# A change to a kernel

A Trainium2 kernel in raw Bass for eight cores. Each change is traced through the code before it is run; then its result is given, and at the end why.

## The reference

~~~python
import numpy as np
import jax
import jax.numpy as jnp
def _softmax(x, axis=-1):
    return jax.nn.softmax(x, axis=axis)
def _gelu(x):
    return jax.nn.gelu(x, approximate=True)
def _silu(x):
    return jax.nn.silu(x)
def _sigmoid(x):
    return jax.nn.sigmoid(x)
def _layernorm(x, axis=-1, eps=1e-5):
    m = jnp.mean(x, axis=axis, keepdims=True)
    v = jnp.var(x, axis=axis, keepdims=True)
    return (x - m) / jnp.sqrt(v + eps)
def _scatter_add(tgt, idx, src, axis=0):
    return tgt.at[idx].add(src)
def _segment_sum(src, seg, n):
    return jax.ops.segment_sum(src, seg, n)
kernel_name = 'mk_conv_preact_d2_conv_nhwc256_b5a441'
def setup_inputs(seed: int = 0):
    np.random.seed(seed)
    _w = jnp.asarray
    def _rec_inputs():
        import jax
        import jax.numpy as jnp
        _gk = jax.random.key(seed)
        x = -8.268e-05 + 0.9999 * jax.random.normal(jax.random.fold_in(_gk, 1), (16, 112, 112, 256), jnp.float32)
        return x
    x = _rec_inputs()
    def _L0_conv_setup():
        import jax, jax.numpy as jnp
        import numpy as np
        @jax.custom_vjp
        def ste_sign(x):
            return jnp.where(x >= 0, jnp.ones((), x.dtype), -jnp.ones((), x.dtype))
        def _ste_fwd(x):
            return (ste_sign(x), x)
        def _ste_bwd(x, g):
            return (g * (jnp.abs(x) <= 1).astype(g.dtype),)
        ste_sign.defvjp(_ste_fwd, _ste_bwd)
        key = jax.random.key(seed)
        k1, k2 = jax.random.split(key)
        x = jax.random.normal(k1, (16, 112, 112, 256), dtype=jnp.float32)
        kernel = jax.random.normal(k2, (3, 3, 256, 1), dtype=jnp.float32) * 0.1
        return {'x': x, 'kernel': kernel}
    _L0_conv_all = _L0_conv_setup()
    _L0_conv_in = {k: v for k, v in _L0_conv_all.items() if k in ('kernel', )}
    del _L0_conv_all
    def _L1_conv_setup():
        import jax, jax.numpy as jnp
        import numpy as np
        @jax.custom_vjp
        def ste_sign(x):
            return jnp.where(x >= 0, jnp.ones((), x.dtype), -jnp.ones((), x.dtype))
        def _ste_fwd(x):
            return (ste_sign(x), x)
        def _ste_bwd(x, g):
            return (g * (jnp.abs(x) <= 1).astype(g.dtype),)
        ste_sign.defvjp(_ste_fwd, _ste_bwd)
        key = jax.random.key(seed)
        k1, k2 = jax.random.split(key)
        x = jax.random.normal(k1, (16, 112, 112, 256), dtype=jnp.float32)
        kernel = jax.random.normal(k2, (3, 3, 256, 1), dtype=jnp.float32) * 0.1
        return {'x': x, 'kernel': kernel}
    _L1_conv_all = _L1_conv_setup()
    _L1_conv_in = {k: v for k, v in _L1_conv_all.items() if k in ('kernel', )}
    del _L1_conv_all
    return {
        "x": x,
        "L0_conv_kernel": _L0_conv_in["kernel"],
        "L1_conv_kernel": _L1_conv_in["kernel"],
    }
def reference(x, L0_conv_kernel, L1_conv_kernel):
    import jax
    import jax.numpy as jnp
    def _L0_conv_ref(x, kernel):
        import jax, jax.numpy as jnp
        import numpy as np
        @jax.custom_vjp
        def ste_sign(x):
            return jnp.where(x >= 0, jnp.ones((), x.dtype), -jnp.ones((), x.dtype))
        def _ste_fwd(x):
            return (ste_sign(x), x)
        def _ste_bwd(x, g):
            return (g * (jnp.abs(x) <= 1).astype(g.dtype),)
        ste_sign.defvjp(_ste_fwd, _ste_bwd)
        xq = ste_sign(x)
        kq = ste_sign(kernel)
        kh, kw, C, mult = kernel.shape
        rhs = kq.reshape(kh, kw, 1, C * mult)
        out = jax.lax.conv_general_dilated(xq, rhs, window_strides=(1, 1), padding='SAME', feature_group_count=C, dimension_numbers=('NHWC', 'HWIO', 'NHWC'))
        return out
    def _L1_conv_ref(x, kernel):
        import jax, jax.numpy as jnp
        import numpy as np
        @jax.custom_vjp
        def ste_sign(x):
            return jnp.where(x >= 0, jnp.ones((), x.dtype), -jnp.ones((), x.dtype))
        def _ste_fwd(x):
            return (ste_sign(x), x)
        def _ste_bwd(x, g):
            return (g * (jnp.abs(x) <= 1).astype(g.dtype),)
        ste_sign.defvjp(_ste_fwd, _ste_bwd)
        xq = ste_sign(x)
        kq = ste_sign(kernel)
        kh, kw, C, mult = kernel.shape
        rhs = kq.reshape(kh, kw, 1, C * mult)
        out = jax.lax.conv_general_dilated(xq, rhs, window_strides=(1, 1), padding='SAME', feature_group_count=C, dimension_numbers=('NHWC', 'HWIO', 'NHWC'))
        return out
    def _gn(v, G=32, eps=1e-5):
        B_, H_, W_, C_ = v.shape
        g = v.reshape(B_, H_, W_, G, C_ // G)
        m = jnp.mean(g, axis=(1, 2, 4), keepdims=True)
        s = jnp.var(g, axis=(1, 2, 4), keepdims=True)
        return ((g - m) / jnp.sqrt(s + eps)).reshape(v.shape)
    def _ln_c(v, eps=1e-6):
        m = jnp.mean(v, axis=-1, keepdims=True)
        s = jnp.var(v, axis=-1, keepdims=True)
        return (v - m) / jnp.sqrt(s + eps)
    def _ln_t(v, eps=1e-5):
        m = jnp.mean(v, axis=-1, keepdims=True)
        s = jnp.var(v, axis=-1, keepdims=True)
        return (v - m) / jnp.sqrt(s + eps)
    def _to_tokens(v):
        B_, H_, W_, C_ = v.shape
        return v.reshape(B_, H_ * W_, C_)
    def _from_tokens(t, like):
        return t.reshape(like.shape)
    x = x + _L0_conv_ref(_gn(x), L0_conv_kernel)
    x = x + _L1_conv_ref(_gn(x), L1_conv_kernel)
    return x
_drawn_inputs = setup_inputs
def setup_inputs(seed=0):
    import zlib
    import numpy as np
    out = dict(_drawn_inputs(seed))
    spreads = {}
    factors = {}
    for name, (base, spread) in spreads.items():
        noise = np.random.default_rng([zlib.crc32(name.encode()), seed]).standard_normal(out[name].shape)
        drawn = base * np.exp(spread * noise) if base else spread * noise
        out[name] = jnp.asarray(drawn.astype(out[name].dtype))
    for name, factor in factors.items():
        out[name] = (out[name] * factor).astype(out[name].dtype)
    return out
~~~

## The kernel

This version passes the check below. Lines that stand in the diff are not repeated here, as marked.

~~~python
from contextlib import ExitStack
import numpy as np
import concourse.bass as bass
from concourse import mybir
from concourse.bass_utils import run_bass_kernel_spmd
ALU = mybir.AluOpType
ACT = mybir.ActivationFunctionType
F32 = mybir.dt.float32
BF16 = mybir.dt.bfloat16
FP8 = mybir.dt.float8e4
U32 = mybir.dt.uint32
BYTE = mybir.dt.uint8
NCORES = 8
N, H, W, C = 16, 112, 112, 256
GROUP = 8
# ... lines 16 to 42 stand in the diff
MEANS0_AT = MEAN1_AT + PAIR
# ... lines 44 to 98 stand in the diff
        image_sum_ready = sem("image_sum_ready")
        conv_sum_ready = sem("conv_sum_ready")
        own_mean0_ready = sem("own_mean0_ready")
# ... lines 102 to 118 stand in the diff
            j = i % PAIR
            return slots[0:H, i // PAIR % SLOTS, :, j * W:(j + 1) * W]
        def means1_and_carried(p):
            return slots[0:H, p % SLOTS, 0, MEAN1_AT:MEANS0_AT + PAIR]
        def means1(p):
# ... lines 124 to 193 stand in the diff
                        sp.wait_ge(added, HALVES * p + half + 1)
                        store(p, channels_of(half))
# ... lines 196 to 233 stand in the diff
                                     accum_out=image_sum(i)).then_inc(image_sum_ready, 1)
            def sum_conv(i):
                p = i // PAIR
                act.wait_ge(conv0_ready, p + 1)
                if p >= SUMS:
                    act.wait_ge(totals_ready, p - SUMS + 1)
                if i >= RING:
                    act.wait_ge(conv_sum_ready, i - RING + 1)
# ... lines 242 to 263 stand in the diff
            for p in range(PAIRS):
                for j in range(PAIR):
                    sum_conv(p * PAIR + j)
                end = min(summed + 2 * PAIR, (p + 1 + LEAD) * PAIR, ITEMS)
                for i in range(summed, end):
# ... lines 269 to 291 stand in the diff
            dve.wait_ge(tap_sums_ready, 2)
# ... lines 293 to 327 stand in the diff
                channels = channels_of(half)
                for i in range(p * PAIR, (p + 1) * PAIR):
                    nc.vector.scalar_tensor_tensor(sign_of(1, i, channels), slot_of(i)[:, channels, :], mean1_of(i),
                                                   item(i)[:, channels, :], ALU.add, ALU.is_le).then_inc(sign1_ready, 1)
            def add(p, half):
                dve.wait_ge(conv1_ready, HALVES * p + half + 1)
                channels = channels_of(half)
                where = pair(p)[:, :, channels, :]
                taken = slots[0:H, p % SLOTS, channels, 0:PAIR * W].rearrange("h c (j w) -> h j c w", j=PAIR)
                nc.vector.tensor_tensor(where, where, taken, ALU.subtract).then_inc(added, 1)
            for i in range(SLOTS * PAIR):
                sign0(i)
            for p in range(PAIRS):
                take_means(p)
# ... lines 342 to 352 stand in the diff
                for _ in range(count):
                    nc.tensor.matmul(slots[:, SLOTS - 1, GROUP - 1, 0:M], idle[:, :], idle[:, :], start=True, stop=True,
# ... lines 355 to 363 stand in the diff
                    where, what = means1_and_carried(p), pair_sums[:, p % SUMS, :]
                else:
# ... lines 366 to 397 stand in the diff
            pe.wait_ge(constants_set, CONSTANTS)
            bring_own_mean0(0)
# ... lines 400 to 430 stand in the diff
~~~

## The check

Each version is built for the chip and then run in the instruction-level simulator with its race detector on. The run must end, and the outputs must be finite and agree with the reference within bounds. A version can fail by a data race, a semaphore race, a deadlock, NaN or inf, wrong values, a read of memory that it has not written, or a refusal by the build. The simulator fills memory that was never written with NaN and refuses most reads of bytes that still belong to an earlier tile. The race detector takes semaphore waits and drains, with what follows from them, as order. Queue order serves between TensorE's matmuls and transposes, except in the row-tile case below; on another engine it does not order a compute instruction's write after an earlier compute instruction's read, whatever the distance. It also counts as data races, when nothing orders them, two engines on one PSUM bank and 32-partition quadrant, reads included; two matmuls from different row tiles of one tiling mode into one bank and quadrant; and two Pool instructions in which different Q7 cores both read or both write the same 16 partitions, the cores being counted from each operand's start partition. A wait on an engine's compute instruction covers its earlier compute instructions. Most reads of SBUF or PSUM bytes last written under another tensor's name are refused, padding included.

## Change 1, to the kernel above

~~~diff
--- before.py
+++ after.py
@@ -16,27 +16,24 @@
 CC = C // NCORES
 GROUPS = CC // GROUP
 ITEMS = GROUPS * N
-BLOCK = 4
-BLOCKS = ITEMS // BLOCK
 LAYERS = 2
 TAPS = 3
 M = 128
 PITCH = H + 1
 BAND_ROW = TAPS * PITCH
-CHANNEL_BANDS = LAYERS * BAND_ROW
-GAP = M - PITCH + 1
-FIRST_BANDS = GROUP * CHANNEL_BANDS
-OTHERS_AT = FIRST_BANDS + GAP
-BANDS = CC * CHANNEL_BANDS + GAP
-BAND_W = BANDS + GAP
-ROW_W = M + BANDS + M
-BAND_ROWS = CC * LAYERS
-FIRST_ROWS = GROUP * LAYERS
+GROUP_ROWS = GROUP * LAYERS
+GROUP_BANDS = GROUP_ROWS * BAND_ROW
+REGION = GROUP_BANDS + M - PITCH + 1
+ROW_W = M + REGION
+BAND_RING = 2
 COPIES = 28
-BUFFERS = 7
 PAIR = 2
 PAIRS = ITEMS // PAIR
-BLOCK_PAIRS = BLOCK // PAIR
+GROUP_PAIRS = N // PAIR
+BUFFERS = 15
+FETCHED = 8
+SINGLE_PAIRS = 3
+SINGLE = SINGLE_PAIRS * PAIR
 SLOTS = 2
 SLOT_PITCH = 256
 MEAN1_AT = PAIR * W
@@ -44,55 +41,57 @@
 HALVES = 2
 HALF = GROUP // HALVES
 BANK_CHANNELS = 512 // SLOT_PITCH
-SINGLE_BLOCKS = 3
-SINGLE = SINGLE_BLOCKS * BLOCK
 LEAD = 4
-BEFORE_ROWS = 2
-BEFORE_BANDS = 4
-BEFORE_OTHERS = 8
-WARM_UP = (40, 14, 4)
+PLACE_PAIR, STORE_ROWS_PAIR, LOAD_BANDS_PAIR = 0, 1, 3
+WARM_UP = (50, 14, 4)
 RING = 2
 SUMS = 8
 HALVED = 1
-CONSTANTS = 7
+CONSTANTS = 9
+FIRST_FILLS = 2
 DMA = 16
+STEEP = 2.0 ** 127
+def twice(half_word):
+    return float(np.array([half_word << 16 | half_word], np.uint32).view(np.float32)[0])
 def sign_conv_kernel(nc, x, k, out):
-    band_rows = nc.dram_tensor("band_rows", [COPIES, ROW_W], BYTE, kind="Internal").ap()
+    band_rows = nc.dram_tensor("band_rows", [COPIES, GROUPS, ROW_W], BYTE, kind="Internal").ap()
     with ExitStack() as ctx:
         def sb(name, shape, dt):
             return ctx.enter_context(nc.sbuf_tensor(name, shape, dt))
         def sem(name):
             return ctx.enter_context(nc.semaphore(name))
-        blocks = sb("blocks", [H, BUFFERS, BLOCK, GROUP, W], F32)
-        bands = sb("bands", [H + 1, BAND_W], FP8)
+        pairs = sb("pairs", [H, BUFFERS, PAIR, GROUP, W], F32)
+        bands = sb("bands", [H + 1, BAND_RING, REGION], FP8)
         signs = [sb(f"signs{layer}", [H + 1, RING, GROUP, PAIR, W + 2], BF16) for layer in range(LAYERS)]
         unread = [sb(f"unread{layer}", [H, RING, GROUP, W], BF16) for layer in range(LAYERS)]
         pair_sums = sb("pair_sums", [H, SUMS, 2 * PAIR], F32)
         means = sb("means", [H, SLOTS, 2 * PAIR], F32)
+        minus_means0 = sb("minus_means0", [H, SLOTS, PAIR], F32)
         conv_sums = sb("conv_sums", [H, SUMS, PAIR], F32)
         compared = sb("compared", [H, GROUP, W], BF16)
+        steep = sb("steep", [H, GROUP, W], BF16)
         averager = sb("averager", [H, H], F32)
         idle = sb("idle", [H, M], BF16)
-        taps = sb("taps", [BAND_ROWS, TAPS, TAPS], F32)
-        tap_rows = sb("tap_rows", [BAND_ROWS, BAND_ROW + 1], FP8)
-        zeros = sb("zeros", [COPIES, M], FP8)
-        tap_sums = sb("tap_sums", [BAND_ROWS, 3, TAPS], F32)
-        sum_rows = sb("sum_rows", [BAND_ROWS, BAND_ROW + 1], FP8)
+        probe = sb("probe", [H, 1], BF16)
+        row_taps = sb("row_taps", [COPIES, GROUPS, GROUP_ROWS, TAPS, TAPS], F32)
+        rows = sb("rows", [COPIES, ROW_W], FP8)
+        taps = sb("taps", [GROUPS * GROUP_ROWS, TAPS, TAPS], F32)
+        tap_sums = sb("tap_sums", [GROUPS * GROUP_ROWS, 3, TAPS], F32)
+        sum_rows = sb("sum_rows", [GROUPS * GROUP_ROWS, BAND_ROW + 1], FP8)
         slots = ctx.enter_context(nc.psum_tensor("slots", [M, SLOTS, GROUP, SLOT_PITCH], F32))
+        idle_set = sem("idle_set")
+        rows_cleared = sem("rows_cleared")
+        constants_set = sem("constants_set")
+        first_ones_set = sem("first_ones_set")
+        row_taps_loaded = sem("row_taps_loaded")
+        row_taps_signed = sem("row_taps_signed")
+        taps_placed = sem("taps_placed")
         taps_loaded = sem("taps_loaded")
-        idle_set = sem("idle_set")
-        zeros_set = sem("zeros_set")
         taps_signed = sem("taps_signed")
-        taps_placed = sem("taps_placed")
         tap_sums_ready = sem("tap_sums_ready")
         sum_rows_ready = sem("sum_rows_ready")
-        first_rows_stored = sem("first_rows_stored")
-        other_rows_stored = sem("other_rows_stored")
-        first_bands = sem("first_bands")
-        other_bands = sem("other_bands")
-        first_sums = sem("first_sums")
-        other_sums = sem("other_sums")
-        constants_set = sem("constants_set")
+        rows_stored = sem("rows_stored")
+        bands_loaded = [sem(f"bands_loaded{g}") for g in range(GROUPS)]
         first_loaded = [sem(f"first_loaded{i}") for i in range(SINGLE)]
         loaded = [sem(f"loaded{b}") for b in range(BUFFERS)]
         stored = [sem(f"stored{b}") for b in range(BUFFERS)]
@@ -102,17 +101,19 @@
         totals_ready = sem("totals_ready")
         means_ready = sem("means_ready")
         means_taken = sem("means_taken")
+        minus_means_ready = sem("minus_means_ready")
         compared_ready = sem("compared_ready")
+        steep_ready = sem("steep_ready")
+        first_sign0_ready = sem("first_sign0_ready")
         sign0_ready = sem("sign0_ready")
         conv0_ready = sem("conv0_ready")
         sign1_ready = sem("sign1_ready")
         conv1_ready = sem("conv1_ready")
         added = sem("added")
         def pair(p):
-            b, q = divmod(p, BLOCK_PAIRS)
-            return blocks[:, b % BUFFERS, q * PAIR:(q + 1) * PAIR, :, :]
+            return pairs[:, p % BUFFERS, :, :, :]
         def item(i):
-            return pair(i // PAIR)[:, i % PAIR, :, :]
+            return pairs[:, i // PAIR % BUFFERS, i % PAIR, :, :]
         def channels_of(half):
             return slice(half * HALF, (half + 1) * HALF)
         def slot_of(i):
@@ -124,70 +125,61 @@
             return slots[0:H, p % SLOTS, 0, MEAN1_AT:MEANS0_AT]
         def mean1_of(i):
             return means[:, i // PAIR % SLOTS, i % PAIR:i % PAIR + 1]
-        def mean0_of(i):
-            if i < SLOTS * PAIR:
-                return slots[0:H, i // PAIR, i % PAIR * BANK_CHANNELS, MEANS0_AT:MEANS0_AT + 1]
-            return means[:, i // PAIR % SLOTS, PAIR + i % PAIR:PAIR + i % PAIR + 1]
+        def own_mean0(i):
+            return slots[0:H, i // PAIR, i % PAIR * BANK_CHANNELS, MEANS0_AT:MEANS0_AT + 1]
+        def minus_mean0(i):
+            return minus_means0[:, i // PAIR % SLOTS, i % PAIR:i % PAIR + 1]
         def image_sums(p):
             return pair_sums[:, (p - SLOTS) % SUMS, PAIR:2 * PAIR]
         def image_sum(i):
             return image_sums(i // PAIR)[:, i % PAIR:i % PAIR + 1]
-        def by_scalar(i):
-            return SLOTS * PAIR <= i < ITEMS and i % PAIR == 1
-        def scalar_signs(i):
-            return sum(map(by_scalar, range(i)))
         def sign_of(layer, i, channels):
             return signs[layer][0:H, i // PAIR % RING, channels, i % PAIR, 1:W + 1]
         def halved(p):
             return p >= PAIRS - HALVED
-        def store_rows(queue, first, end, at, signal):
-            queue.dma_start(
-                band_rows[:, M + at:M + at + (end - first) * BAND_ROW].rearrange("r (c t) -> c r t", c=end - first),
-                tap_rows[first:end, 0:BAND_ROW].bitcast(BYTE).unsqueeze(1).broadcast_to([end - first, COPIES, BAND_ROW])
-            ).then_inc(signal, DMA)
-        def store_zeros(queue, at, count, signal):
-            queue.dma_start(band_rows[:, at:at + count], zeros[:, 0:count].bitcast(BYTE)).then_inc(signal, DMA)
-        def load_bands(queue, first, end, signal):
-            for h in range(0, H, COPIES):
-                src = bass.AP(band_rows.tensor, M + 1 - h + first, [[ROW_W - 1, COPIES], [1, end - first]])
-                queue.dma_start(bands[h:h + COPIES, first:end].bitcast(BYTE), src).then_inc(signal, DMA)
-        def load_sums(queue, first, end, at, signal):
-            end_at = at + (end - first) * BAND_ROW
-            queue.dma_start(bands[H:H + 1, at:end_at].bitcast(BYTE).rearrange("p (c t) -> p c t", c=end - first),
-                            sum_rows[first:end, 0:BAND_ROW].bitcast(BYTE)).then_inc(signal, DMA)
-            queue.dma_start(bands[H:H + 1, end_at:end_at + GAP].bitcast(BYTE), zeros[0:1, 0:GAP].bitcast(BYTE)
-                            ).then_inc(signal, DMA)
+        def place_taps(g):
+            row = rows[:, M:M + GROUP_BANDS].rearrange("r (c d t) -> r c d t", d=TAPS, t=PITCH)
+            for dy in range(TAPS):
+                nc.vector.tensor_scalar(row[:, :, :, TAPS - 1 - dy], row_taps[:, g, :, dy, :],
+                                        -4.0, None, ALU.mult, saturate=False).then_inc(taps_placed, 1)
+        def load_bands(queue, g, parts):
+            for h in range(parts.start * COPIES, parts.stop * COPIES, COPIES):
+                src = bass.AP(band_rows.tensor, g * ROW_W + M + 1 - h, [[GROUPS * ROW_W - 1, COPIES], [1, REGION - 1]])
+                queue.dma_start(bands[h:h + COPIES, g % BAND_RING, 0:REGION - 1].bitcast(BYTE), src
+                                ).then_inc(bands_loaded[g], DMA)
+        def load_sums(queue, g):
+            queue.dma_start(bands[H:H + 1, g % BAND_RING, 0:GROUP_BANDS].bitcast(BYTE).rearrange("p (c t) -> p c t", c=GROUP_ROWS),
+                            sum_rows[g * GROUP_ROWS:(g + 1) * GROUP_ROWS, 0:BAND_ROW].bitcast(BYTE)
+                            ).then_inc(bands_loaded[g], DMA)
         block = ctx.enter_context(nc.Block())
         @block.sync
         def _(sp):
-            def load(b):
-                if b >= BUFFERS:
-                    sp.wait_ge(stored[b % BUFFERS], b // BUFFERS * BLOCK_PAIRS * DMA)
-                sp.dma_start(blocks[:, b % BUFFERS, :, :, :], x[b]).then_inc(loaded[b % BUFFERS], DMA)
-            def load_first(i):
-                sp.dma_start(item(i), x[i // BLOCK, :, i % BLOCK, :, :]).then_inc(first_loaded[i], DMA)
+            def load_item(i):
+                sp.dma_start(item(i), x[i // PAIR, :, i % PAIR, :, :]).then_inc(first_loaded[i], DMA)
+            def load(p):
+                if p >= BUFFERS:
+                    sp.wait_ge(stored[p % BUFFERS], p // BUFFERS * DMA)
+                sp.dma_start(pair(p), x[p]).then_inc(loaded[p % BUFFERS], DMA)
             def store(p, channels):
-                b, q = divmod(p, BLOCK_PAIRS)
-                sp.dma_start(out[b, :, q * PAIR:(q + 1) * PAIR, channels, :], pair(p)[:, :, channels, :]
-                             ).then_inc(stored[b % BUFFERS], DMA)
-            for i in range(BEFORE_ROWS):
-                load_first(i)
-            sp.wait_ge(first_rows_stored, 3 * DMA)
-            for i in range(BEFORE_ROWS, BEFORE_BANDS):
-                load_first(i)
-            sp.wait_ge(first_bands, H // COPIES * DMA)
-            for i in range(BEFORE_BANDS, BEFORE_OTHERS):
-                load_first(i)
+                sp.dma_start(out[p, :, :, channels, :], pair(p)[:, :, channels, :]).then_inc(stored[p % BUFFERS], DMA)
+            def store_rows(g):
+                sp.wait_ge(taps_placed, TAPS * (g + 1))
+                sp.dma_start(band_rows[:, g, :], rows[:, :].bitcast(BYTE)).then_inc(rows_stored, DMA)
+            sp.dma_start(row_taps[:, :, :, :, :].rearrange("r g c a b -> r (g c a b)"),
+                         bass.AP(k.tensor, 0, [[0, COPIES], [1, GROUPS * GROUP_ROWS * TAPS * TAPS]])
+                         ).then_inc(row_taps_loaded, DMA)
+            load_item(0)
+            store_rows(0)
+            load_item(1)
+            sp.wait_ge(constants_set, CONSTANTS)
+            sp.wait_ge(rows_stored, DMA)
+            load_bands(sp, 0, slice(0, 2))
             sp.wait_ge(sum_rows_ready, 3)
-            load_sums(sp, FIRST_ROWS, BAND_ROWS, OTHERS_AT, other_sums)
-            store_zeros(sp, ROW_W - M, M, other_rows_stored)
-            store_rows(sp, FIRST_ROWS, BAND_ROWS, OTHERS_AT, other_rows_stored)
-            for i in range(BEFORE_OTHERS, SINGLE):
-                load_first(i)
-            sp.wait_ge(other_rows_stored, 2 * DMA)
-            load_bands(sp, OTHERS_AT, BAND_W, other_bands)
-            for b in range(SINGLE_BLOCKS, BUFFERS):
-                load(b)
+            load_sums(sp, 0)
+            for i in range(PAIR, SINGLE):
+                load_item(i)
+            for p in range(SINGLE_PAIRS, FETCHED):
+                load(p)
             for p in range(PAIRS):
                 if halved(p):
                     for half in range(HALVES):
@@ -196,38 +188,69 @@
                 else:
                     sp.wait_ge(added, HALVES * (p + 1))
                     store(p, slice(0, GROUP))
-                b, q = divmod(p, BLOCK_PAIRS)
-                if q == BLOCK_PAIRS - 1 and b >= 1 and b - 1 + BUFFERS < BLOCKS:
-                    load(b - 1 + BUFFERS)
+                if p + FETCHED < PAIRS:
+                    load(p + FETCHED)
+                g = p // GROUP_PAIRS + 1
+                if g < GROUPS and p % GROUP_PAIRS == STORE_ROWS_PAIR:
+                    store_rows(g)
+                if g < GROUPS and p % GROUP_PAIRS == LOAD_BANDS_PAIR:
+                    sp.wait_ge(rows_stored, DMA * (g + 1))
+                    if g >= BAND_RING:
+                        sp.wait_ge(conv1_ready, HALVES * GROUP_PAIRS * (g - 1))
+                    load_bands(sp, g, slice(0, H // COPIES))
+                    load_sums(sp, g)
             for b in range(BUFFERS):
-                sp.wait_ge(stored[b], sum(HALVES if halved(p) else 1 for p in range(PAIRS)
-                                          if p // BLOCK_PAIRS % BUFFERS == b) * DMA)
+                sp.wait_ge(stored[b], sum(HALVES if halved(p) else 1 for p in range(PAIRS) if p % BUFFERS == b) * DMA)
         @block.gpsimd
         def _(pool):
-            nc.gpsimd.memset(signs[0][96:H + 1, :, :, :, :], -1.0).then_inc(constants_set, 1)
-            nc.gpsimd.memset(signs[1][96:H + 1, :, :, :, :], 1.0).then_inc(constants_set, 1)
-            pool.wait_ge(constants_set, 2)
-            for layer, beside in enumerate((-0.5, 0.5)):
-                for edge in (0, W + 1):
-                    nc.gpsimd.memset(signs[layer][0:H, :, :, :, edge:edge + 1], beside).then_inc(constants_set, 1)
-            nc.gpsimd.memset(averager[:, :], 1.0 / (H * W * GROUP)).then_inc(constants_set, 1)
-            for p in range(PAIRS):
+            fills = [(averager[:, :], 1.0 / (H * W * GROUP)),
+                     (bands[96:H + 1, :, GROUP_BANDS:].bitcast(F32), 0.0),
+                     (signs[0][96:H + 1, 1, :, :, :].bitcast(F32), twice(0xBF80))]
+            fills += [(signs[1][96:H + 1, r, :, :, :].bitcast(F32), twice(0x3F80)) for r in range(RING)]
+            fills += [(signs[layer][0:H, :, :, :, edge:edge + 1], beside)
+                      for layer, beside in enumerate((-0.5, 0.5)) for edge in (0, W + 1)]
+            pool.wait_ge(first_ones_set, 1)
+            for count, (where, value) in enumerate(fills):
+                if count == FIRST_FILLS:
+                    pool.wait_ge(taps_placed, TAPS)
+                if count:
+                    pool.wait_ge(constants_set, count)
+                nc.gpsimd.memset(where, value).then_inc(constants_set, 1)
+            def clip0(i):
+                nc.gpsimd.tensor_scalar(sign_of(0, i, slice(0, GROUP)), (compared if i % PAIR else steep)[:, :, :],
+                                        0.0, -1.0, ALU.min, ALU.max).then_inc(sign0_ready, 1)
+            def total(p):
                 pool.wait_ge(conv_sum_ready, PAIR * (p + 1))
                 if p >= SUMS:
                     pool.wait_ge(means_ready, p - SUMS + 1)
                 nc.gpsimd.tensor_tensor(pair_sums[:, p % SUMS, 0:PAIR], image_sums(p), conv_sums[:, p % SUMS, :],
                                         ALU.subtract).then_inc(totals_ready, 1)
+            total(0)
+            for p in range(PAIRS - 1):
+                if p + SLOTS < PAIRS:
+                    even, odd = (p + SLOTS) * PAIR, (p + SLOTS) * PAIR + 1
+                    pool.wait_ge(minus_means_ready, p + 1)
+                    if p:
+                        pool.wait_ge(sign0_ready, PAIR * p)
+                    nc.gpsimd.tensor_scalar(steep[:, :, :], item(even), minus_mean0(even), STEEP,
+                                            ALU.add, ALU.mult).then_inc(steep_ready, 1)
+                    pool.wait_ge(conv0_ready, p + 1)
+                    pool.wait_ge(steep_ready, p + 1)
+                    clip0(even)
+                    pool.wait_ge(compared_ready, p + 1)
+                    clip0(odd)
+                total(p + 1)
         @block.scalar
         def _(act):
             def sum_image(i):
-                b, j = divmod(i, BLOCK)
+                p = i // PAIR
                 if i < SINGLE:
                     act.wait_ge(first_loaded[i], DMA)
-                elif j == 0:
-                    whole = sum(c % BUFFERS == b % BUFFERS for c in range(SINGLE_BLOCKS, b + 1))
-                    act.wait_ge(loaded[b % BUFFERS], whole * DMA)
-                if i // PAIR >= SUMS:
-                    act.wait_ge(totals_ready, i // PAIR - SUMS + 1)
+                elif i % PAIR == 0:
+                    whole = sum(q % BUFFERS == p % BUFFERS for q in range(SINGLE_PAIRS, p + 1))
+                    act.wait_ge(loaded[p % BUFFERS], whole * DMA)
+                if p >= SUMS:
+                    act.wait_ge(totals_ready, p - SUMS + 1)
                 if i >= RING:
                     act.wait_ge(image_sum_ready, i - RING + 1)
                 nc.scalar.activation(unread[0][:, i % RING, :, :], item(i), ACT.Copy,
@@ -242,22 +265,18 @@
                 nc.scalar.activation(unread[1][:, i % RING, :, :], slot_of(i), ACT.Copy,
                                      accum_out=conv_sums[:, p % SUMS, i % PAIR:i % PAIR + 1]).then_inc(conv_sum_ready, 1)
             def compare(i):
-                act.wait_ge(means_taken, i // PAIR - SLOTS + 1)
-                if scalar_signs(i):
-                    act.wait_ge(sign0_ready, max(filter(by_scalar, range(i))) + 1)
-                nc.scalar.activation(compared[:, :, :], item(i), ACT.Sign, bias=mean0_of(i), scale=-1.0
-                                     ).then_inc(compared_ready, 1)
+                p = i // PAIR - SLOTS
+                act.wait_ge(minus_means_ready, p + 1)
+                if p:
+                    act.wait_ge(sign0_ready, PAIR * p)
+                nc.scalar.activation(compared[:, :, :], item(i), ACT.Sign, bias=minus_mean0(i)).then_inc(compared_ready, 1)
             act.dma_start(taps[:, :, :], k.rearrange("c l a b -> (c l) a b")).then_inc(taps_loaded, DMA)
-            act.wait_ge(zeros_set, 2)
-            store_zeros(act, 0, M, first_rows_stored)
-            store_zeros(act, M + FIRST_BANDS, GAP, first_rows_stored)
-            act.wait_ge(taps_placed, TAPS)
-            store_rows(act, 0, FIRST_ROWS, 0, first_rows_stored)
+            act.wait_ge(idle_set, 1)
+            nc.scalar.activation(probe[:, :], idle[:, 0:1], ACT.Sign)
             sum_image(0)
-            act.wait_ge(first_rows_stored, 3 * DMA)
-            load_bands(act, 0, OTHERS_AT - 1, first_bands)
-            act.wait_ge(sum_rows_ready, 3)
-            load_sums(act, 0, FIRST_ROWS, 0, first_sums)
+            act.wait_ge(constants_set, CONSTANTS)
+            act.wait_ge(rows_stored, DMA)
+            load_bands(act, 0, slice(2, 4))
             summed = SLOTS * PAIR
             for i in range(1, summed):
                 sum_image(i)
@@ -269,23 +288,22 @@
                     sum_image(i)
                 summed = end
                 if p + SLOTS < PAIRS:
-                    for i in range((p + SLOTS) * PAIR, (p + SLOTS + 1) * PAIR):
-                        if by_scalar(i):
-                            compare(i)
+                    compare((p + SLOTS) * PAIR + 1)
         @block.vector
         def _(dve):
             nc.vector.memset(idle[:, :].bitcast(U32), 0).then_inc(idle_set, 1)
-            nc.vector.memset(tap_rows[:, :].bitcast(U32), 0).then_inc(zeros_set, 1)
-            nc.vector.memset(zeros[:, :].bitcast(U32), 0).then_inc(zeros_set, 1)
+            nc.vector.memset(rows[:, :].bitcast(U32), 0).then_inc(rows_cleared, 1)
+            nc.vector.memset(signs[0][96:H + 1, 0, :, :, :].bitcast(F32), twice(0xBF80)).then_inc(first_ones_set, 1)
+            dve.wait_ge(row_taps_loaded, DMA)
+            nc.vector.tensor_scalar(row_taps[:, 0, :, :, :], row_taps[:, 0, :, :, :], 0.0, 0.5, ALU.is_ge, ALU.subtract
+                                    ).then_inc(row_taps_signed, 1)
+            dve.wait_ge(rows_cleared, 1)
+            dve.wait_ge(row_taps_signed, 1)
+            place_taps(0)
             dve.wait_ge(taps_loaded, DMA)
             nc.vector.tensor_scalar(taps[:, :, :], taps[:, :, :], 0.0, 0.5,
                                     ALU.is_ge, ALU.subtract).then_inc(taps_signed, 1)
             dve.wait_ge(taps_signed, 1)
-            dve.wait_ge(zeros_set, 2)
-            row = tap_rows[:, 0:BAND_ROW].rearrange("c (d t) -> c d t", d=TAPS)
-            for dy in range(TAPS):
-                nc.vector.tensor_scalar(row[:, :, TAPS - 1 - dy], taps[:, dy, :],
-                                        -4.0, None, ALU.mult, saturate=False).then_inc(taps_placed, 1)
             upper, lower, whole = (tap_sums[:, s, :] for s in range(3))
             nc.vector.tensor_tensor(upper, taps[:, 0, :], taps[:, 1, :], ALU.add).then_inc(tap_sums_ready, 1)
             nc.vector.tensor_tensor(lower, taps[:, 1, :], taps[:, 2, :], ALU.add).then_inc(tap_sums_ready, 1)
@@ -293,35 +311,29 @@
             nc.vector.tensor_tensor(whole, upper, taps[:, 2, :], ALU.add).then_inc(tap_sums_ready, 1)
             dve.wait_ge(tap_sums_ready, 3)
             sums = sum_rows[:, 0:BAND_ROW].rearrange("c (d t) -> c d t", d=TAPS)
-            nc.vector.tensor_scalar(sums, whole.unsqueeze(2).broadcast_to([BAND_ROWS, TAPS, PITCH]),
+            nc.vector.tensor_scalar(sums, whole.unsqueeze(2).broadcast_to([GROUPS * GROUP_ROWS, TAPS, PITCH]),
                                     2.0, None, ALU.mult, saturate=False).then_inc(sum_rows_ready, 1)
             dve.wait_ge(sum_rows_ready, 1)
             nc.vector.tensor_scalar(sums[:, :, 0], lower, 2.0, None, ALU.mult,
                                     saturate=False).then_inc(sum_rows_ready, 1)
             nc.vector.tensor_scalar(sums[:, :, H - 1], upper, 2.0, None, ALU.mult,
                                     saturate=False).then_inc(sum_rows_ready, 1)
+            nc.vector.tensor_scalar(row_taps[:, 1:, :, :, :], row_taps[:, 1:, :, :, :], 0.0, 0.5, ALU.is_ge, ALU.subtract
+                                    ).then_inc(row_taps_signed, 1)
             dve.wait_ge(constants_set, CONSTANTS)
             def sign0(i):
-                p = i // PAIR
-                if p >= RING:
-                    dve.wait_ge(conv0_ready, p - RING + 1)
-                if by_scalar(i):
-                    dve.wait_ge(compared_ready, scalar_signs(i + 1))
-                    nc.vector.tensor_scalar(sign_of(0, i, slice(0, GROUP)), compared[:, :, :], 0.0, 1.0,
-                                            ALU.is_le, ALU.subtract).then_inc(sign0_ready, 1)
-                else:
-                    if p < SLOTS:
-                        dve.wait_ge(own_mean0_ready, i + 1)
-                    else:
-                        dve.wait_ge(means_taken, p - SLOTS + 1)
-                    nc.vector.tensor_scalar(sign_of(0, i, slice(0, GROUP)), item(i), mean0_of(i), 1.0,
-                                            ALU.is_ge, ALU.subtract).then_inc(sign0_ready, 1)
+                dve.wait_ge(own_mean0_ready, i + 1)
+                nc.vector.tensor_scalar(sign_of(0, i, slice(0, GROUP)), item(i), own_mean0(i), 1.0,
+                                        ALU.is_ge, ALU.subtract).then_inc(first_sign0_ready, 1)
             def take_means(p):
                 dve.wait_ge(means_ready, p + 1)
-                taken, brought = means[:, p % SLOTS, :], means1_and_carried(p)
-                if p + SLOTS >= PAIRS:
-                    taken, brought = means[:, p % SLOTS, 0:PAIR], means1(p)
-                nc.vector.tensor_copy(taken, brought).then_inc(means_taken, 1)
+                if p + SLOTS < PAIRS:
+                    carried = means1_and_carried(p)
+                    nc.vector.tensor_copy(means[:, p % SLOTS, :], carried).then_inc(means_taken, 1)
+                    nc.vector.tensor_scalar(minus_means0[:, p % SLOTS, :], carried[:, PAIR:], -1.0, None, ALU.mult
+                                            ).then_inc(minus_means_ready, 1)
+                else:
+                    nc.vector.tensor_copy(means[:, p % SLOTS, 0:PAIR], means1(p)).then_inc(means_taken, 1)
             def bit1(p, half):
                 if p >= RING:
                     dve.wait_ge(conv1_ready, HALVES * (p - RING + 1))
@@ -342,11 +354,13 @@
                 dve.wait_ge(means_taken, p + 1)
                 for half in range(HALVES):
                     bit1(p, half)
-                if p + SLOTS < PAIRS:
-                    for i in range((p + SLOTS) * PAIR, (p + SLOTS + 1) * PAIR):
-                        sign0(i)
                 for half in range(HALVES):
                     add(p, half)
+                g = p // GROUP_PAIRS + 1
+                if g < GROUPS and p % GROUP_PAIRS == PLACE_PAIR:
+                    dve.wait_ge(row_taps_signed, 2)
+                    dve.wait_ge(rows_stored, DMA * g)
+                    place_taps(g)
         @block.tensor
         def _(pe):
             def warm_up(count):
@@ -355,9 +369,9 @@
                                      skip_group_check=True)
             def bring_own_mean0(i):
                 pe.wait_ge(image_sum_ready, i + 1)
-                nc.tensor.matmul(mean0_of(i), averager[:, :], image_sum(i),
+                nc.tensor.matmul(own_mean0(i), averager[:, :], image_sum(i),
                                  start=True, stop=True, skip_group_check=True).then_inc(own_mean0_ready, 1)
-            def means(p):
+            def bring_means(p):
                 pe.wait_ge(totals_ready, p + 1)
                 if p + SLOTS < PAIRS:
                     pe.wait_ge(image_sum_ready, (p + SLOTS + 1) * PAIR)
@@ -366,32 +380,28 @@
                     where, what = means1(p), pair_sums[:, p % SUMS, 0:PAIR]
                 nc.tensor.matmul(where, averager[:, :], what,
                                  start=False, stop=True, skip_group_check=True).then_inc(means_ready, 1)
-            def conv(layer, p):
-                g = p * PAIR // N
-                if layer == 0:
-                    if p == 0:
-                        pe.wait_ge(first_bands, H // COPIES * DMA)
-                        pe.wait_ge(first_sums, 2 * DMA)
-                    elif p * PAIR == N:
-                        pe.wait_ge(other_bands, H // COPIES * DMA)
-                        pe.wait_ge(other_sums, 2 * DMA)
-                    pe.wait_ge(sign0_ready, (p + 1) * PAIR)
-                for half in range(HALVES):
-                    if layer == 1:
-                        pe.wait_ge(sign1_ready, (HALVES * p + half + 1) * PAIR)
-                    elif p >= SLOTS:
-                        pe.wait_ge(added, HALVES * (p - SLOTS) + half + 1)
-                    for c in range(half * HALF, (half + 1) * HALF):
-                        for dx in range(TAPS):
-                            at = (((g * GROUP + c) * LAYERS + layer) * TAPS + dx) * PITCH + (GAP if g else 0)
-                            last = nc.tensor.matmul(
-                                slots[:, p % SLOTS, c, 0:PAIR * W], bands[:, at:at + M],
-                                signs[layer][:, p % RING, c, :, dx:dx + W],
-                                start=(layer == 0 and c % BANK_CHANNELS == 0 and dx == 0),
-                                stop=(layer == 1 and dx == TAPS - 1), skip_group_check=True)
-                    if layer == 1:
-                        last.then_inc(conv1_ready, 1)
-                if layer == 0:
+            def conv(layer, p, half):
+                g = p // GROUP_PAIRS
+                if layer == 1:
+                    pe.wait_ge(sign1_ready, (HALVES * p + half + 1) * PAIR)
+                elif p < SLOTS:
+                    pe.wait_ge(first_sign0_ready, (p + 1) * PAIR)
+                else:
+                    pe.wait_ge(sign0_ready, (p - SLOTS + 1) * PAIR)
+                    pe.wait_ge(added, HALVES * (p - SLOTS) + half + 1)
+                if layer == 0 and p % GROUP_PAIRS == 0 and half == 0:
+                    pe.wait_ge(bands_loaded[g], (H // COPIES + 1) * DMA)
+                for c in range(half * HALF, (half + 1) * HALF):
+                    for dx in range(TAPS):
+                        at = ((c * LAYERS + layer) * TAPS + dx) * PITCH
+                        last = nc.tensor.matmul(
+                            slots[:, p % SLOTS, c, 0:PAIR * W], bands[:, g % BAND_RING, at:at + M],
+                            signs[layer][:, p % RING, c, :, dx:dx + W],
+                            start=(layer == 0 and c % BANK_CHANNELS == 0 and dx == 0),
+                            stop=(layer == 1 and dx == TAPS - 1), skip_group_check=True)
+                if layer == 1:
+                    last.then_inc(conv1_ready, 1)
+                elif half == HALVES - 1:
                     last.then_inc(conv0_ready, 1)
             pe.wait_ge(idle_set, 1)
             warm_up(WARM_UP[0])
@@ -400,31 +410,36 @@
             warm_up(WARM_UP[1])
             bring_own_mean0(1)
             warm_up(WARM_UP[2])
-            conv(0, 0)
+            conv(0, 0, 0)
+            conv(0, 0, 1)
             bring_own_mean0(2)
             bring_own_mean0(3)
-            conv(0, 1)
-            means(0)
+            conv(0, 1, 0)
+            bring_means(0)
+            conv(0, 1, 1)
             for p in range(PAIRS):
-                conv(1, p)
+                conv(1, p, 0)
+                conv(1, p, 1)
+                if p + SLOTS < PAIRS:
+                    conv(0, p + SLOTS, 0)
                 if p + 1 < PAIRS:
-                    means(p + 1)
-                if p + SLOTS < PAIRS:
-                    conv(0, p + SLOTS)
+                    bring_means(p + 1)
+                if p + SLOTS < PAIRS:
+                    conv(0, p + SLOTS, 1)
 def build_program():
     nc = bass.Bass("TRN2", target_bir_lowering=False)
-    x = nc.dram_tensor("x", [BLOCKS, H, BLOCK, GROUP, W], F32, kind="ExternalInput").ap()
+    x = nc.dram_tensor("x", [PAIRS, H, PAIR, GROUP, W], F32, kind="ExternalInput").ap()
     k = nc.dram_tensor("k", [CC, LAYERS, TAPS, TAPS], F32, kind="ExternalInput").ap()
-    out = nc.dram_tensor("out", [BLOCKS, H, BLOCK, GROUP, W], F32, kind="ExternalOutput").ap()
+    out = nc.dram_tensor("out", [PAIRS, H, PAIR, GROUP, W], F32, kind="ExternalOutput").ap()
     sign_conv_kernel(nc, x, k, out)
     return nc
 def kernel(x, L0_conv_kernel, L1_conv_kernel):
-    x = np.asarray(x).reshape(N // BLOCK, BLOCK, H, W, NCORES, GROUPS, GROUP).transpose(4, 5, 0, 2, 1, 6, 3)
-    x = np.ascontiguousarray(x).reshape(NCORES, BLOCKS, H, BLOCK, GROUP, W)
+    x = np.asarray(x).reshape(N // PAIR, PAIR, H, W, NCORES, GROUPS, GROUP).transpose(4, 5, 0, 2, 1, 6, 3)
+    x = np.ascontiguousarray(x).reshape(NCORES, PAIRS, H, PAIR, GROUP, W)
     k = np.stack([np.asarray(a).reshape(TAPS, TAPS, C).transpose(2, 0, 1)
                   for a in (L0_conv_kernel, L1_conv_kernel)], axis=1)
     in_maps = [{"x": x[c], "k": np.ascontiguousarray(k[c * CC:(c + 1) * CC])} for c in range(NCORES)]
     res = run_bass_kernel_spmd(build_program(), in_maps, core_ids=list(range(NCORES)))
     out = np.stack([res.results[c]["out"] for c in range(NCORES)])
-    out = out.reshape(NCORES, GROUPS, N // BLOCK, H, BLOCK, GROUP, W).transpose(2, 4, 3, 6, 0, 1, 5)
+    out = out.reshape(NCORES, GROUPS, N // PAIR, H, PAIR, GROUP, W).transpose(2, 4, 3, 6, 0, 1, 5)
     return np.ascontiguousarray(out).reshape(N, H, W, C)
~~~

### Trace

1. Hunks in order.
 - Constants: 4-item blocks become pairs (`BUFFERS = 15`, `FETCHED = 8`). `BAND_RING = 2`, `REGION`, `CONSTANTS = 9` and `STEEP = 2.0 ** 127` are new.
 - Buffers: `pairs`, ringed `bands`, `minus_means0`, `steep`, `probe`, `row_taps` and `rows` come in; `zeros` and `tap_rows` go. Semaphores change to match.
 - Helpers: `own_mean0`, `minus_mean0`, `place_taps`, `load_bands`, `load_sums`.
 - SP: pair loads, with later groups' bands fetched in the loop.
 - Pool: chained fills, `steep` and `clip0`.
 - ACT: `compare` uses the negated mean, and there is a probe.
 - DVE: `sign0` only for items 0 to 3; `minus_means0` written; `place_taps(g)` in the loop.
 - PE: `conv` by half, with `bring_means` between halves.
 - Host: pair layout.

2. Sizes. `ITEMS` is 64, `PAIRS` 32, `GROUP_PAIRS` 8, `BAND_ROW` 339, `GROUP_BANDS` 5424, `REGION` 5440, `ROW_W` 5568. SBUF per partition: pairs 107520, bands 10880, signs 14592, unread 7168, rows 5568, row_taps 2304, steep and compared 3584, the rest under 2 KiB. That is about 153,000 bytes, far below 208 KiB. The bitcasts to 4 bytes have even shapes: 5424 and 5440 divide by 4, and 114 bf16 make 57 words.

3. Is the band picture right? Partition r of part h reads row offset 129 - h - r + column. The lowest is 129 - 111 = 18 and the highest 129 + 5438 = 5567, inside the row. Tap index is m + 1 - h; at -110 it wraps to t = 3, which the `rows` memset left zero. Matmuls reach `at` = 47*113 = 5311, so columns stop at 5438. The loads cover 0..5438 of partitions 0..111. Partition 112 gets 0..5423 from `load_sums` and the tail from Pool's fill. No unwritten byte is read.

4. Can the fills collide? There are 1 + 1 + 1 + 2 + 4 = 9 fills, matching `CONSTANTS`. Each waits on `constants_set` for the one before, so changing the start partition from 0 to 96 is ordered across Q7 cores. `first_ones_set` orders DVE's ring slot 0 before Pool's edges. `taps_placed` at 3 does not depend on Pool. SP and ACT wait for 9 before writing `bands`.

5. Band ring. Group 0 has 2 + 2 loads and one sums DMA, 5*16 = 80, as `(H // COPIES + 1) * DMA` asks. Group 1: DVE places at p = 0 after `rows_stored` 16, SP stores at p = 1 after `taps_placed` 6, and loads at p = 3 after 32. Group 2 at p = 11 waits for `conv1_ready` 16, the whole of group 0. Group 3 at p = 19 waits for 32. PE first needs group 2 in trip 14, so nothing circles. `place_taps(g)` waits for `rows_stored` DMA*g, ordering its overwrite after the store's read.

6. Pair buffers. `load(15)` is issued after store 7 and waits for `stored[0]` 16. `load(30)` waits for 32, pairs 0 and 15. Slot 1 ends with pairs 1, 16 and halved 31, four stores, and the final wait sums to 64. For `loaded`, pair 15 counts 1 and pair 18 counts 2 (3 and 18). The item readers on ACT, Pool and DVE all precede `added` through image sums, sign and conv semaphores.

7. Do the scratch tiles have write-after-read gaps? Trip p rewrites `steep` after `sign0_ready` 2p, which covers both clips of the previous trip; ACT rewrites `compared` after the same count. Clips wait for `steep_ready` and `compared_ready` p + 1, and for `conv0_ready` p + 1 before overwriting the sign ring slot. `minus_means0` slot p % 2 is rewritten in `take_means(p + 2)`. That waits for `means_ready` p + 3, issued after `conv(0, p + 3, 0)`, which waited for `sign0_ready` 2(p + 2), so the readers are done.

8. Sums. `sum_image` for pair P waits for `totals_ready` P - 7. Was `bring_means(P - 10)`, the old reader of that slot, complete? `total(P - 8)` needs `conv0_ready` P - 7, from `conv(0, P - 8, 1)`, issued after `bring_means(P - 9)`. Matmuls complete in program order, so it was.

9. PSUM. `bring_means(0)` writes bank 0 of slot 0 after `totals_ready` 1, so ACT has read both items. In trip 0, `conv(0, 2, 0)` writes channels 0..3 after `added` 1, while DVE may read channels 4..7, different banks. `bring_means(1)` writes slot 1 after ACT's sums of pair 1, and after its startup reads, which PE's wait for `first_sign0_ready` 4 covers, DVE touches that slot only after `means_ready` 2. The second DVE read of the carried means precedes the `sign1_ready` instructions that PE awaits. The channel-0 start in `conv(0, p, 0)` clears the bank's written-bits, so the mean columns are overwritten rather than added to, as the PSUM page of the Trainium skill describes.

10. Is there a startup or tail cycle? ACT trip 0 sums images 4..7 after `sum_conv(0)` and `sum_conv(1)`; `bring_means(0)` needs `image_sum_ready` 6. PE reaches it after `conv(0, 1, 0)`, whose signs need only startup sums. Pool trip 0 needs `minus_means_ready` 1, `conv0_ready` 1 and `compared_ready` 1, all coming before PE's wait for `sign0_ready` 2. Pool makes totals 0..31, with clips through p = 29, giving 60 increments; PE's last wait is (31 - 2 + 1)*2 = 60.

11. Sign arithmetic. ACT gives Sign(x - mean); min with 0 and max with -1 gives 0 or -1, and equality gives 0. Pool multiplies x - mean by 2^127. Any ordinary nonzero gap goes below -1 or above 0, so the bits are right. The host transposes in and out match `p // GROUP_PAIRS`.

12. Does `STEEP` overflow? Where |x - mean| is at least 2, about one element in twenty, the fp32 product is 2^128 or more, beyond fp32. Unless the output cast saturates, `steep` holds infinities. The next instruction clips +inf to 0 and -inf to -1; no zero times infinity or difference of infinities arises, and the clipped bits are finite. The stated rule names the outputs as needing to be finite. Whether an intermediate infinity is itself refused is not shown in the printed lines, and the Trainium skill does not say how such a cast treats it.

13. Weighing. Order, counts, banks and values all close. The riskiest new access is Pool's write of `steep` and the clip that reads it, ordered by `pool.wait_ge(steep_ready, p + 1)` and bounded by `0.0, -1.0, ALU.min, ALU.max`. The remaining doubt is an intermediate infinity being counted as a failure. The forecast is a pass, with E as the alternative.

Verdict before the run: it passes the check (chance of passing: 66 in 100).

### Result

The version produced NaN or inf.

~~~text
NonfiniteError: steep has 4623 nonfinite elements, 4.606784119897959%
~~~

## Trying a fix

Step 12 found it: `steep` is the tile named, and 4623 of its 112 * 8 * 112 = 100352 elements, 4.607 per cent, match its one in twenty with |x - mean| at least 2. The factor must leave headroom above and still push small negative gaps below -1.

~~~diff
--- before.py
+++ after.py
@@ -51,5 +51,5 @@
 FIRST_FILLS = 2
 DMA = 16
-STEEP = 2.0 ** 127
+STEEP = 2.0 ** 100
 def twice(half_word):
     return float(np.array([half_word << 16 | half_word], np.uint32).view(np.float32)[0])
~~~

With 2^100 a product stays finite for gaps below 2^28, far beyond these inputs, in fp32 and after the bf16 cast. Negative gaps of 2^-100 or more still clip to -1, and fp32 differences near these means are much coarser than that. No count, wait or size changes. What remains is an ordering fault or wrong value that the early stop hid; steps 4 to 9 speak against one. Chance of passing: 88 in 100.

The patched version passed the check.

The run confirms that the smaller `STEEP` ends the nonfinite elements and that the check finds no other fault behind them; the patched version was not run on a chip. The patch removes the overflow and adds no order. By the code, the clip takes the old infinities and the new finite products to the same 0 and -1 on these inputs, so the patch satisfies the check and is not expected to change the outputs. The try's limit of 2^28 is exact for the fp32 product only: the bf16 cast rounds to infinity slightly earlier, from 2^28 - 2^19, which is still far beyond these inputs. It gives up only reach at the bottom: a negative gap smaller than 2^-100 would now clip to a fraction instead of -1. The printed lines show no second product with `STEEP` to mend.

## Why change 1 failed

The deciding rule comes from the check as its message applies it: an infinity in an intermediate tile that the next instruction reads can end the run, whatever that instruction makes of it. Before the change these signs came from DVE's `ALU.is_ge` or ACT's `ACT.Sign` on the item and its mean, so no large product was ever stored. By the code, the clip turns the infinities into 0 and -1, so a chip would likely still give correct bits.

The trace in hindsight. Step 12 had the whole fault and step 13 discounted it; its claim that the values "all close" was false for the values stored in `steep`. Step 12 said that the rule "names the outputs as needing to be finite" and that a refused intermediate "is not shown in the printed lines".

The printed check says that "the outputs must be finite", but it also lists "NaN or inf" among the failures without limiting it to outputs. The wider reading covers `steep`, so the arithmetic already in the step should have weighed against a pass. The assumption left unchecked was that only outputs are examined.

Step 12's limit of 2 is right for the fp32 product; the bf16 tile overflows a little earlier, from about 1.996. Step 11 called the bits right for any ordinary gap, which holds for the clipped result but says nothing of the tile between the two instructions. Steps 4 to 9, on the order, the band ring, the buffers and PSUM, hold, and the patched version's pass agrees with them.

To carry over. When a change makes a sign by multiplying by a large power of two and clipping, multiply the largest input gap by the scale against the range of the intermediate tile's dtype. A clip in the next instruction does not help where the check also covers intermediates.
